# A change to a kernel

A Trainium2 kernel in raw Bass. Each change is traced through the code before it is run; then its result is given, and at the end why.

## The inputs

From the reference program:

~~~python
kernel_name = 'mk_prb_d1_jaxref_r8_335738'
_drawn_inputs = setup_inputs
def setup_inputs(seed: int=0):
    np.random.seed(seed)
    _w = jnp.asarray
    def _L0_attn_setup():
        import jax, jax.numpy as jnp
        import numpy as np
        B, T = (4, 256)
        D_MODEL = 128
        N_HEADS = 8
        HEAD_DIM = 32
        KV_LRANK = 64
        def _orthogonalize_per_head(w):
            chunks = w.reshape(N_HEADS, HEAD_DIM, D_MODEL)
            def ns(m):
                A = m @ m.T
                Bm = 1.5 * jnp.eye(HEAD_DIM, dtype=m.dtype) - 0.5 * A
                return Bm @ m
            return jax.vmap(ns)(chunks).reshape(w.shape)
        key = jax.random.key(seed)
        ks = jax.random.split(key, 6)
        def lin(k, out_dim, in_dim):
            bound = 1.0 / np.sqrt(in_dim)
            return jax.random.uniform(k, (out_dim, in_dim), jnp.float32, -bound, bound)
        Wq = _orthogonalize_per_head(lin(ks[0], N_HEADS * HEAD_DIM, D_MODEL))
        return {'x': jax.random.normal(ks[1], (B, T, D_MODEL), jnp.float32), 'Wq': Wq, 'Wkv_down': lin(ks[2], KV_LRANK, D_MODEL), 'Wk_up': lin(ks[3], N_HEADS * HEAD_DIM, KV_LRANK), 'Wv_up': lin(ks[4], N_HEADS * HEAD_DIM, KV_LRANK), 'Wo': lin(ks[5], D_MODEL, N_HEADS * HEAD_DIM)}
    _L0_attn_in = _L0_attn_setup()
    def _L0_ffn_setup():
        import jax, jax.numpy as jnp
        import numpy as np
        B, T, D, F, E = (4, 256, 128, 512, 8)
        key = jax.random.key(seed)
        k = jax.random.split(key, 7)
        x = jax.random.normal(k[0], (B, T, D), dtype=jnp.float32)
        wr = jax.random.normal(k[1], (D,), dtype=jnp.float32)
        br = jnp.zeros((), dtype=jnp.float32)
        W1 = jax.random.normal(k[2], (E, D, F), dtype=jnp.float32) * 0.02
        b1 = jnp.zeros((E, F), dtype=jnp.float32)
        W2 = jax.random.normal(k[3], (E, F, D), dtype=jnp.float32) * 0.02
        b2 = jnp.zeros((E, D), dtype=jnp.float32)
        return {'x': x, 'wr': wr, 'br': br, 'W1': W1, 'b1': b1, 'W2': W2, 'b2': b2}
    _L0_ffn_in = _L0_ffn_setup()
    _d = {'L0_attn_x': _L0_attn_in['x'], 'L0_attn_Wq': _L0_attn_in['Wq'], 'L0_attn_Wkv_down': _L0_attn_in['Wkv_down'], 'L0_attn_Wk_up': _L0_attn_in['Wk_up'], 'L0_attn_Wv_up': _L0_attn_in['Wv_up'], 'L0_attn_Wo': _L0_attn_in['Wo'], 'L0_ffn_wr': _L0_ffn_in['wr'], 'L0_ffn_br': _L0_ffn_in['br'], 'L0_ffn_W1': _L0_ffn_in['W1'], 'L0_ffn_b1': _L0_ffn_in['b1'], 'L0_ffn_W2': _L0_ffn_in['W2'], 'L0_ffn_b2': _L0_ffn_in['b2']}
    _x0 = _d['L0_attn_x']
    _d['L0_attn_x'] = jax.random.normal(jax.random.fold_in(jax.random.key(seed), 1), (32, 256, 128), dtype=_x0.dtype)
    del _x0
    return _d
def setup_inputs(seed=0):
    import zlib
    import numpy as np
    out = dict(_drawn_inputs(seed))
    spreads = {'L0_ffn_b1': (0.0, 0.8), 'L0_ffn_b2': (0.0, 0.8)}
    factors = {'L0_attn_Wq': 7.008,
     'L0_attn_Wkv_down': 4.32,
     'L0_attn_Wk_up': 6.992,
     'L0_attn_Wv_up': 4.04,
     'L0_attn_Wo': 4.083,
     'L0_ffn_wr': 6.754,
     'L0_ffn_W1': 8.0,
     'L0_ffn_W2': 8.0}
    for name, (base, spread) in spreads.items():
        noise = np.random.default_rng([zlib.crc32(name.encode()), seed]).standard_normal(out[name].shape)
        drawn = base * np.exp(spread * noise) if base else spread * noise
        out[name] = jnp.asarray(drawn.astype(out[name].dtype))
    for name, factor in factors.items():
        out[name] = (out[name] * factor).astype(out[name].dtype)
    return out
~~~

## The kernel

This version passes the check below. Parts that the changes do not touch are left out, as marked.

~~~python
from contextlib import ExitStack
import concourse.bass as bass
from concourse import mybir
P = 128
F32 = mybir.dt.float32
F16 = mybir.dt.float16
I32 = mybir.dt.int32
ALU = mybir.AluOpType
ACT = mybir.ActivationFunctionType
AX = mybir.AxisListType
WS = 16.0
EPS = 1e-5
def attention_moe_block(nc, x, wqT, wkvd, wkupT, wvupT, woT, wr, br, W1, b1T, W2, b2, out):
    B, T, D = x.shape
    HD = 32
    NH = wqT.shape[1] // HD
    R = wkvd.shape[0]
    E, _, F = W1.shape
    NTOK = B * T
    NC = NTOK // P
    SB = 4 * P
    NSB = NTOK // SB
    HG = 4
    NG = NH // HG
    NU = NSB * NG
# ... lines 26 to 32 stand in the diff
    W1E = 2 * F + 8
    WE = W1E + 2 * F
    SCALE = float(HD) ** -0.5
# ... lines 36 to 39 left out
    xsort = nc.dram_tensor("xsort", (NT * P, D), F32).ap()
    ysort = nc.dram_tensor("ysort", (NT * P, D), F32).ap()
    wsplit = nc.dram_tensor("wsplit", (E, P, WE // 2), F32).ap()
    with ExitStack() as ctx:
        def sb(name, shape, dt):
            return ctx.enter_context(nc.sbuf_tensor(name, shape, dt))
        def sem(name):
            return ctx.enter_context(nc.semaphore(name))
        acc = sb("acc", [P, NC, D], F32)
        xn_all = sb("xn_all", [P, NC, D], F32)
        wf32 = xn_all[:, :, :].rearrange("p c d -> p (c d)")
# ... lines 51 to 53 left out
        stk = sb("stk", [P, 4, 2, HG, SB], F16)
# ... lines 55 to 64 left out
        wk_s = sb("wk_s", [D, 2, NH * HD], F16)
        wv_s = sb("wv_s", [D, 2, NH * HD], F16)
        wo_s = sb("wo_s", [P, NG, D], F32)
# ... lines 68 to 74 stand in the diff
        route = sb("route", [P, 184], F32)
        b2s = sb("b2s", [P, D], F16)
        pos = sb("pos", [P, NC], I32)
        texp = sb("texp", [P, 88], I32)
# ... lines 79 to 86 left out
        wq_f, wkup_f, wvup_f = prob_f[:, 1024:1280], prob_f[0:R, 1280:1536], prob_f[0:R, 1536:1792]
        wkvd_f = prob_f[0:R, 1792:1920]
# ... lines 89 to 92 left out
        lnb = padd_f[:, 384:384 + NC * 6].rearrange("p (s c) -> p s c", c=NC)
        ones16 = padd_f[0:16, 768:768 + SB // 2].bitcast(F16)
        keys, kf, kgt, ef = (padd_f[:, 1024 + 64 * i:1088 + 64 * i] for i in range(4))
# ... lines 96 to 101 stand in the diff
        cum = oT_f[:, 1536:2048].rearrange("p (e c) -> p e c", e=E)
        place = rinv[:, :, :].rearrange("p a t -> p (a t)")
        ct_e, iota_t, tsum = route[:, 0:8], route[:, 8:96], route[:, 96:184]
# ... lines 105 to 109 left out
        cmp = xTh[:, 0:1408].bitcast(F32).rearrange("p (t e) -> p t e", e=E)
# ... lines 111 to 115 left out
        hh = split[:, 0, :, :]
        hl = split[:, 1, :, :]
# ... lines 118 to 123 stand in the diff
        sp_small = sem("sp_small")
        sp_x0 = [sem(f"sp_x0_{i}") for i in range(4)]
        sp_x = [sem(f"sp_x{i}") for i in range(4)]
        sp_zero = sem("sp_zero")
# ... lines 128 to 133 stand in the diff
        act_cast = sem("act_cast")
        dve_set = sem("dve_set")
        pe_fold = sem("pe_fold")
# ... lines 137 to 140 left out
        dve_ln = sem("dve_ln")
# ... lines 142 to 151 left out
        dve_rt = sem("dve_rt")
# ... lines 153 to 155 left out
        pe_v = sem("pe_v")
        act_qh = sem("act_qh")
        act_kh = sem("act_kh")
        dve_ql = sem("dve_ql")
# ... lines 160 to 166 stand in the diff
        act_mT = sem("act_mT")
        sp_mrow = sem("sp_mrow")
# ... lines 169 to 178 left out
        pool_scat = [sem(f"pool_scat{i}") for i in range(2)]
        sp_ld = [sem(f"sp_ld{i}") for i in range(2)]
        sp_st = [sem(f"sp_st{i}") for i in range(2)]
        pe_fT = sem("pe_fT")
        dve_fTh = sem("dve_fTh")
        sp_b1 = sem("sp_b1")
        sp_w1 = [sem(f"sp_w1_{i}") for i in range(NB)]
# ... lines 186 to 195 left out
        def experts_of(first, count, engine):
            return nc.values_load_multi_w_load_instructions(
                texp[0:1, first + 2:first + 2 + count], engines=[engine], min_val=0, max_val=E - 1,
                skip_runtime_bounds_check_because="a count of 0 to 8 experts, limited to 7 on the chip")[1]
# ... lines 200 to 203 left out
        def _(sp):
# ... lines 205 to 210 left out
            def load_x(q):
                sp.dma_start(acc_of(q * NC // 4, NC // 4), rows_of(x_rows, q * NC // 4, NC // 4)).then_inc(sp_x[q], 16)
            load_x(1)
            for dst, src in ((wq_f, wqT), (wkvd_f, wkvd), (wkup_f, wkupT), (wvup_f, wvupT),
# ... lines 215 to 217 left out
                sp.dma_start(dst, src).then_inc(sp_small, 16)
            load_x(2)
            load_x(3)
            def load_weights(e):
# ... lines 222 to 234 stand in the diff
            def load_stack(v, k):
                def part(row, side, src):
                    sp.dma_start(stk[row:row + 32, k % 4, side, :, :], split[:, k % 2, src, :]
                                 ).then_inc(sp_stk[k % 4], 16)
                sp.wait_ge(act_qh, v + 1)
                part(64, 1, 1)
                part(0, 1, 1)
                sp.wait_ge(dve_ql, v + 1)
                part(32, 1, 3)
                sp.wait_ge(act_kh, v + 1)
                part(64, 0, 2)
                part(32, 0, 2)
                sp.wait_ge(dve_kl, v + 1)
                part(0, 0, 0)
            def store_out(s, chunk, row):
# ... lines 250 to 260 stand in the diff
                    s = u - NU // 2 - 2
# ... lines 262 to 283 stand in the diff
                             ).then_inc(sp_ld[g % 2], 16)
            def store_group(g):
                sp.wait_ge(dve_y, 4 * g + 4)
                sp.dma_start(ysort[4 * P * g:4 * P * (g + 1), :].rearrange("(c p) d -> p c d", p=P),
                             ys[:, 4 * (g % 2):4 * (g % 2) + 4, :]).then_inc(sp_st[g % 2], 16)
            def load_w1(t, e):
# ... lines 290 to 339 stand in the diff
            with sp.Fori(NIT // 2 + 1, NIT - 1) as it:
                body(it, 1, False, False)
# ... lines 342 to 344 left out
            sp.wait_ge(sp_out, 16 * NSB)
        @block.gpsimd
        def _(pool):
            c = [0]
            def step(ins):
                c[0] += 1
                ins.then_inc(pool_const, 1)
                pool.wait_ge(pool_const, c[0])
            step(nc.gpsimd.memset(ident[:], 0.0))
            step(nc.gpsimd.affine_select(out=ident[:], in_=ident[:], compare_op=ALU.not_equal, fill=1.0,
                                         base=0, pattern=[[-1, P]], channel_multiplier=1))
            step(nc.gpsimd.tensor_copy(ident16[:], ident[:]))
# ... lines 357 to 363 stand in the diff
            step(nc.gpsimd.iota(iota_ei, pattern=[[1, E]], base=0, channel_multiplier=0))
            step(nc.gpsimd.iota(iota_ti, pattern=[[1, 88]], base=-2, channel_multiplier=0))
            step(nc.gpsimd.tensor_copy(iota_e, iota_ei))
            step(nc.gpsimd.tensor_copy(iota_t, iota_ti))
            def norm(s):
                pool.wait_ge(dve_ln, s // 4 + 1)
                for ch in (4 * s + 2, 4 * s + 3):
                    ins = nc.gpsimd.tensor_scalar(xn_all[:, ch, :], acc[:, ch, :], lnb[:, 3, ch:ch + 1],
                                                  lnb[:, 4, ch:ch + 1], ALU.mult, ALU.add)
                ins.then_inc(pool_xn, 1)
            def weights_low(e):
                pool.wait_ge(act_w, e + 1)
                nc.gpsimd.tensor_tensor(
                    wblk[e % 3][:, :, 1, :], wstage[e % 4].rearrange("p (b n) -> p b n", b=8),
                    wblk[e % 3][:, :, 0, :], ALU.subtract).then_inc(pool_lo, 1)
            def router_weights():
                pool.wait_ge(sp_small, 16 * 10)
# ... lines 381 to 400 left out
            def hidden_low(t, k):
                pool.wait_ge(dve_hh, t + 1)
                nc.gpsimd.tensor_tensor(hl[:, k, :], h32[:, k % 2, :], hh[:, k, :], ALU.subtract).then_inc(pool_hl, 1)
            def hidden_lows():
# ... lines 405 to 413 stand in the diff
                    in_=xn_all[:, j, :], in_offset=None).then_inc(pool_scat[g % 2], 16)
            def gather(s, i):
# ... lines 416 to 418 left out
                nc.gpsimd.indirect_dma_start(
                    out=yg[:, s % 2, i, :], out_offset=None, in_=ysort,
                    in_offset=bass.IndirectOffsetOnAxis(ap=pos[:, j:j + 1], axis=0)
                ).then_inc(pool_g[s % 2], 16)
# ... lines 423 to 429 stand in the diff
                        pool.wait_ge(sp_st[par], 16 * NT // 8)
                done = 0
# ... lines 432 to 448 left out
        def _(act):
            n = [0]
            def cast(dst, src, scale):
                n[0] += 1
                nc.scalar.activation(dst, src, ACT.Copy, scale=scale).then_inc(act_cast, 1)
            def norm(s):
                for ch in (4 * s, 4 * s + 1):
                    ins = nc.scalar.activation(xn_all[:, ch, :], acc[:, ch, :], ACT.Identity,
                                               scale=lnb[:, 3, ch:ch + 1], bias=lnb[:, 4, ch:ch + 1])
                ins.then_inc(act_xn, 1)
            def evac(s):
                act.wait_ge(pe_xT, s + 1)
                nc.scalar.activation(xTh[:, s * SB:(s + 1) * SB], bank[2 + s % 3], ACT.Copy).then_inc(act_xTh, 1)
            def expert_weights(e):
                act.wait_ge(sp_w[e % 4], 32 * (e // 4 + 1))
                if e >= 3:
                    act.wait_ge(sp_ws[e % 3], 32 * (e // 3))
                nc.scalar.activation(wblk[e % 3][:, :, 0, :], wstage[e % 4].rearrange("p (b n) -> p b n", b=8),
                                     ACT.Copy, scale=WS)
                nc.scalar.activation(wstage[e % 4], wstage[e % 4], ACT.Copy, scale=WS).then_inc(act_w, 1)
            def q_high(v, k, b=6):
# ... lines 470 to 473 left out
                nc.scalar.activation(split[:, k % 2, 1, :], bank[b], ACT.Copy,
                                     scale=1.0 / WS).then_inc(act_qh, 1)
            def k_high(v, k, b=7):
# ... lines 477 to 480 left out
                nc.scalar.activation(split[:, k % 2, 2, :], bank[b], ACT.Copy,
                                     scale=1.0 / WS).then_inc(act_kh, 1)
            def root(q):
                cols = slice(q * NC // 4, (q + 1) * NC // 4)
                act.wait_ge(dve_var, q + 1)
                nc.scalar.activation(lnb[:, 2, cols], lnb[:, 1, cols], ACT.Sqrt).then_inc(act_sd, 1)
            def v_copy(v, k):
                act.wait_ge(pe_v, v + 1)
                if not isinstance(v, int) or v >= 4:
                    act.wait_ge(pe_pv, v * 2 - 4 - 2 * (k % 2))
                nc.scalar.activation(vt[:, (k // 2) % 2, 2 * (k % 2):2 * (k % 2) + 2, :].rearrange("p a c -> p (a c)"),
                                     bank[6], ACT.Copy, scale=1.0 / WS).then_inc(act_v, 1)
            def exp(u, n, first):
# ... lines 494 to 497 left out
                nc.scalar.activation(prob[:, bb, h, :, :].rearrange("p a c -> p (a c)"), bank[2 + n % 2],
                                     ACT.Exp, scale=SCALE).then_inc(act_exp, 1)
            def recip(b, par):
# ... lines 501 to 503 left out
                nc.scalar.activation(lnl[:], bank[4 + par][:, T:2 * T], ACT.Ln).then_inc(act_ln, 1)
# ... lines 505 to 507 left out
                nc.scalar.activation(rinv[:, par, :], lnl[:], ACT.Exp, scale=-1.0).then_inc(act_rinv, 1)
            def max_T(w, b=4):
                act.wait_ge(pe_mT, w + 1)
                if not isinstance(w, int) or w > 0:
# ... lines 512 to 521 stand in the diff
                    if qk:
                        q_high(u + 3, k + 3)
# ... lines 524 to 530 left out
                    if nxt:
                        max_T(u + 1)
# ... lines 533 to 543 stand in the diff
                    act.wait_ge(pool_hl, t - 1)
                b1 = w1_f[:, t % NB, F:F + FC]
# ... lines 546 to 549 left out
                ins.then_inc(act_h32, 1)
            root(0)
# ... lines 552 to 564 stand in the diff
                    cast(b1c[:], b1c[:], WS)
                    cast(b2s[0:E, :], b2_f[0:E, :], WS)
                    cast(b2s[32:32 + E, :], b2_f[32:32 + E, :], WS)
# ... lines 568 to 597 stand in the diff
            for t in range(NT):
                hidden_out(t)
# ... lines 600 to 603 left out
            for bb in range(2):
                recip(2 * NU - 2 + bb, bb)
# ... lines 606 to 611 stand in the diff
            V.memset(b2s[:], 0.0).then_inc(dve_set, 1)
            c = [0]
            def step(ins):
                c[0] += 1
                ins.then_inc(dve_keys, 1)
                dve.wait_ge(dve_keys, c[0])
            def statistics(s):
                if s < 4:
                    dve.wait_ge(sp_x0[s], 16)
                else:
                    dve.wait_ge(sp_x[s // 4], 16)
                for ch in range(4 * s, 4 * s + 4):
                    V.bn_stats(stats[:, ch:ch + 1, :], acc[:, ch:ch + 1, :]).then_inc(dve_stat, 1)
            def variance(q):
                ch = slice(q * NC // 4, (q + 1) * NC // 4)
                dve.wait_ge(dve_stat, (q + 1) * NC // 4)
                me, m2e, mo, m2o = (stats[:, ch, i] for i in (1, 2, 4, 5))
                V.tensor_tensor(lnb[:, 5, ch], me, mo, ALU.add).then_inc(dve_stat2, 1)
                V.tensor_tensor(lnb[:, 2, ch], m2e, m2o, ALU.add).then_inc(dve_stat2, 1)
                step(V.tensor_tensor(lnb[:, 0, ch], me, mo, ALU.subtract))
                step(V.tensor_tensor(lnb[:, 1, ch], lnb[:, 0, ch], lnb[:, 0, ch], ALU.mult))
                step(V.tensor_scalar(lnb[:, 1, ch], lnb[:, 1, ch], 0.25, EPS, ALU.mult, ALU.add))
                dve.wait_ge(dve_stat2, 2 * q + 2)
                V.tensor_scalar(lnb[:, 0, ch], lnb[:, 5, ch], 0.5, None, ALU.mult)
                V.scalar_tensor_tensor(lnb[:, 1, ch], lnb[:, 2, ch], 1.0 / D, lnb[:, 1, ch],
                                       ALU.mult, ALU.add).then_inc(dve_var, 1)
            def scale_bias(q):
                ch = slice(q * NC // 4, (q + 1) * NC // 4)
                dve.wait_ge(act_sd, q + 1)
                step(V.reciprocal(lnb[:, 3, ch], lnb[:, 2, ch]))
                dve.wait_ge(dve_var, q + 1)
                V.scalar_tensor_tensor(lnb[:, 4, ch], lnb[:, 0, ch], -1.0, lnb[:, 3, ch],
                                       ALU.mult, ALU.mult).then_inc(dve_ln, 1)
                dve.wait_ge(dve_ln, q + 1)
            def low_T(s):
                dve.wait_ge(act_xTh, s + 1)
                cols = slice(s * SB, (s + 1) * SB)
                V.tensor_tensor(xTl[:, cols], bank[2 + s % 3], xTh[:, cols], ALU.subtract).then_inc(dve_xTl, 1)
# ... lines 650 to 654 left out
            def q_low(v, k, b=6):
                low_part(v, k, dve_ql, act_qh, 1, 3, b)
            def k_low(v, k, b=7):
                low_part(v, k, dve_kl, act_kh, 2, 0, b)
            def low(dst, src, high, scale):
                V.scalar_tensor_tensor(dst, src, scale, high, ALU.mult, ALU.subtract).then_inc(dve_ws, 1)
# ... lines 661 to 667 left out
            def expert_ids(part):
                if part == 0:
                    dve.wait_ge(pool_const, 13)
                    dve.wait_ge(pe_key, NSB)
# ... lines 672 to 676 left out
                else:
# ... lines 678 to 681 left out
                    V.tensor_tensor(oh, ef.unsqueeze(1).broadcast_to([P, E, NC]),
                                    iota_e.unsqueeze(2).broadcast_to([P, E, NC]), ALU.is_equal).then_inc(dve_rt, 1)
            def ranks(part):
                if part == 0:
                    dve.wait_ge(pe_rank, 1)
                    V.tensor_tensor_scan(cum.rearrange("p e c -> p (e c)"), place,
                                         bank[5], 0.0, ALU.mult, ALU.add).then_inc(dve_rank, 1)
# ... lines 689 to 692 left out
                if part == 2:
                    dve.wait_ge(pe_rank, 2)
                    V.tensor_tensor(cum, bank[5].rearrange("p (e c) -> p e c", e=E), cum, ALU.add).then_inc(dve_rank, 1)
# ... lines 696 to 707 left out
                if part == 6:
                    step(V.tensor_tensor(cum, cum, oh, ALU.mult))
# ... lines 710 to 722 stand in the diff
                col = 4 * h + 2 * bb
                if n == 0 and (not isinstance(w, int) or w >= 2):
                    dve.wait_ge(pe_mT, w - 1)
                V.tensor_reduce(negm[:, k % 2, col:col + 2], bank[n % 2].rearrange("p (a c) -> p a c", a=2),
                                AX.X, ALU.max, negate=True).then_inc(dve_max, 1)
            def normalise(b, par, k, s):
# ... lines 729 to 731 left out
                V.tensor_tensor(oT[:, (k // 2) % 2, k % 2, par * T:(par + 1) * T], bank[4 + par][:, 0:T],
                                rinv[:, par, :], ALU.mult).then_inc(dve_on, 1)
# ... lines 734 to 747 left out
            def expert_sum(s, par):
                dve.wait_ge(dve_acc, s + 1)
                dve.wait_ge(pool_g[par], (s - par) * 32 + 64)
# ... lines 751 to 757 stand in the diff
                    qk = not (last and k >= 1)
                    for n in range(8):
# ... lines 760 to 762 left out
                        if f and half == 0:
                            if n < 2:
                                expert_ids(n)
                            if n >= 4 and n < 7:
# ... lines 767 to 774 stand in the diff
                            key_add(u, n - 1)
# ... lines 776 to 789 left out
            def tok_high(t):
                dve.wait_ge(pe_fT, t + 1)
# ... lines 792 to 812 left out
            for s in range(4):
                statistics(s)
            variance(0)
# ... lines 816 to 860 stand in the diff
                tok_low(t)
            finish_unit(NU // 2 - 1)
            dve.wait_ge(sp_stk[1], 96 * (NIT // 2 + 1))
            dve.wait_ge(sp_stk[2], 96 * (NIT // 2 + 1))
# ... lines 865 to 880 left out
            residual(NSB - 1)
            expert_sum(NSB - 1, 1)
# ... lines 883 to 891 stand in the diff
                mm(dst, lh, rl, start=False, stop=False)
                return mm(dst, ll, rh, start=False, stop=True)
# ... lines 894 to 901 left out
            def token_T(s):
                pe.wait_ge(act_xn, s + 1)
                pe.wait_ge(pool_xn, s + 1)
                if s >= 3:
                    pe.wait_ge(dve_xTl, s - 2)
                for i in range(4):
                    ins = nc.tensor.transpose(bank[2 + s % 3][:, i * P:(i + 1) * P], xn_all[:, s * 4 + i, :], ident[:])
                ins.then_inc(pe_xT, 1)
            def token_keys(s):
                pe.wait_ge(dve_xTl, s + 1)
                for c in range(4 * s, 4 * s + 4):
                    toks = slice(c * P, (c + 1) * P)
                    mm(bank[5][:, 6 * c:6 * c + 3], xTh[:, toks], wr_s[:, 0:3], start=True, stop=True)
                    ins = mm(bank[5][:, 6 * c + 3:6 * c + 6], xTl[:, toks], wr_s[:, 0:3], start=True, stop=True)
                ins.then_inc(pe_key, 1)
            def proj_v(v, sbv, k, qdone):
# ... lines 918 to 922 left out
                ins.then_inc(pe_v, 1)
            def scores(w, n, k, wslot_round):
                bb, h = n // 4, n % 4
                s = k % 4
                if n == 0:
                    pe.wait_ge(sp_stk[s], wslot_round * 96 + 96)
                if not (isinstance(w, int) and 8 * w + n < 2):
                    pe.wait_ge(dve_max, 8 * w + n - 1)
                for qc in range(2):
                    t0 = bb * T
                    ins = mm(bank[n % 2][:, qc * T:(qc + 1) * T],
                             stk[0:96, s, 1, h, t0 + qc * P:t0 + (qc + 1) * P],
                             stk[0:96, s, 0, h, t0:t0 + T], start=True, stop=True)
                ins.then_inc(pe_s, 1)
            def scores_T(u, n, k):
# ... lines 938 to 942 left out
                for kc in range(2):
                    t0 = bb * T
# ... lines 945 to 985 left out
            def body(it, half, first, last):
                for k in range(UPI):
# ... lines 988 to 993 left out
                    for n in range(8):
# ... lines 995 to 1015 left out
                        if n == 1 and qk:
                            if f:
                                pe.wait_ge(dve_kl, u + 3)
                            elif half == 1 or not first:
                                pe.wait_ge(dve_acc, it * 2 + k // 2 - 1)
# ... lines 1021 to 1030 left out
            def tok_T(t):
                if t % 4 == 0:
                    pe.wait_ge(sp_ld[t // 4 % 2], t // 8 * 16 + 16)
                nc.tensor.transpose(bank[t % 2][:, 0:P], xs[:, t % 8, :], ident[:]).then_inc(pe_fT, 1)
            def hidden(t):
                pe.wait_ge(sp_w1[t % NB], t // NB * 16 + 16)
# ... lines 1037 to 1045 left out
            def output(t, e):
# ... lines 1047 to 1058 left out
                mm(dst[:, 0:D], sel[:, bass.ds(e, 1), :].squeeze(1), b2s[:], start=False, stop=False)
                ins = mm(dst[:, 0:2 * D], hh[:, k, f], hi_lo, start=False, stop=True)
# ... lines 1061 to 1103 stand in the diff
            pe.wait_ge(dve_rt, 3)
            pe.wait_ge(dve_max, 8 * (NU // 2 - 1) + LEAD + 8)
            tok_T(0)
# ... lines 1107 to 1113 stand in the diff
                ex += experts_of(t, 1, mybir.EngineType.PE)
                if t + 2 < NT:
# ... lines 1116 to 1121 stand in the diff
            output(NT - 1, ex[NT - 1])
            pe.wait_ge(dve_y, NT)
# ... lines 1124 to 1163 left out
~~~

## The check

Each version is built for the chip and then run in the instruction-level simulator with its race detector on. The run must end, and the outputs must be finite and agree with the reference within bounds. A version can fail by a data race, a semaphore race, a deadlock, NaN or inf, wrong values, a read of memory that it has not written, or a refusal by the build. The simulator fills memory that was never written with NaN and refuses most reads of bytes that still belong to an earlier tile.

## Change 1, to the kernel above

~~~diff
--- before.py
+++ after.py
@@ -26,7 +26,8 @@
     UPI = 4
     NIT = NU // UPI
     LEAD = 13
-    WSTEP = (4, 5, 7, 8, 10, 11, 13, 14)
+    WSTEP = (6, 8, 10, 12)
+    EARLY = len(WSTEP)
     FC = F // P
     NT = NC + E
     NB = 7
@@ -68,7 +69,6 @@
         ident = sb("ident", [P, P], F32)
         ident16 = sb("ident16", [P, P], F16)
         ones = sb("ones", [P, P], F32)
-        zrow = sb("zrow", [P, D], F32)
         wr_s = sb("wr_s", [D, 4], F16)
         sel = sb("sel", [P, E, P], F16)
         b1c = sb("b1c", [P, E * FC], F32)
@@ -96,6 +96,7 @@
         ki = padd_f[:, 1280:1344].bitcast(I32)
         iota_ti = padd_f[:, 1472:1560].bitcast(I32)
         oT_f = oT[:, :, :, :].rearrange("p a b c -> p (a b c)")
+        zero = oT_f[:, 0:1024]
         oh = oT_f[:, 1024:1280].bitcast(F16).rearrange("p (e c) -> p e c", e=E)
         earlier = oT_f[:, 1280:1344].bitcast(F16)
         onesh = oT_f[:, 1344:1408].bitcast(F16)
@@ -118,6 +119,9 @@
         w2 = wf[:, 0:E * 2 * F]
         w1 = wf[:, E * 2 * F:E * 2 * F + NB * W1E].rearrange("p (a n) -> p a n", a=NB)
         w1_f = wf32[:, E * F:E * F + NB * W1E // 2].rearrange("p (a n) -> p a n", a=NB)
+        lraw = [wf32[:, 4096 + 1024 * i:5120 + 1024 * i] for i in range(2)]
+        lout = [wf32[:, 6144 + 1024 * i:7168 + 1024 * i] for i in range(2)]
+        lblk = [w.bitcast(F16).rearrange("p (b s n) -> p b s n", b=8, s=2) for w in lout]
         yg = wf[:, 0:2048].bitcast(F32).rearrange("p (a c n) -> p a c n", a=2, c=4)
         psum = ctx.enter_context(nc.psum_tensor("psum", [P, 8, 512], F32))
         bank = [psum[:, i, :] for i in range(8)]
@@ -128,6 +132,10 @@
         sp_w = [sem(f"sp_w{i}") for i in range(4)]
         sp_ws = [sem(f"sp_ws{i}") for i in range(3)]
         sp_wf = sem("sp_wf")
+        sp_lw = [sem(f"sp_lw{i}") for i in range(2)]
+        sp_ls = [sem(f"sp_ls{i}") for i in range(2)]
+        act_lw = sem("act_lw")
+        dve_lw = sem("dve_lw")
         pool_const = sem("pool_const")
         pool_lo = sem("pool_lo")
         act_w = sem("act_w")
@@ -160,7 +168,7 @@
         dve_kl = sem("dve_kl")
         act_v = sem("act_v")
         sp_stk = [sem(f"sp_stk{i}") for i in range(4)]
-        sp_ones = [sem(f"sp_ones{i}") for i in range(2)]
+        sp_ones = sem("sp_ones")
         pe_s = sem("pe_s")
         dve_max = sem("dve_max")
         pe_mT = sem("pe_mT")
@@ -222,13 +230,26 @@
                 sp.dma_start(wstage[e % 4][:, 0:F], W1[e]).then_inc(sp_w[e % 4], 16)
                 sp.dma_start(wstage[e % 4][:, F:2 * F].rearrange("p (c d) -> p c d", c=FC),
                              W2[e].rearrange("(c p) d -> p c d", p=P)).then_inc(sp_w[e % 4], 16)
+            zrows = xsort.rearrange("(p n) d -> p (n d)", p=P)
+            def load_late(e):
+                i = e % 2
+                if e >= EARLY + 2:
+                    sp.wait_ge(dve_lw, e - EARLY - 1)
+                sp.dma_start(lraw[i][:, 0:F], W1[e]).then_inc(sp_lw[i], 16)
+                sp.dma_start(lraw[i][:, F:2 * F].rearrange("p (c d) -> p c d", c=FC),
+                             W2[e].rearrange("(c p) d -> p c d", p=P)).then_inc(sp_lw[i], 16)
+            def store_late(e):
+                i = e % 2
+                sp.wait_ge(dve_lw, e - EARLY + 1)
+                sp.dma_start(wsplit[e, :, 0:F], lout[i][:, 0:F]).then_inc(sp_ls[i], 16)
+                sp.dma_start(wsplit[e, :, W1E // 2:], lout[i][:, F:2 * F]).then_inc(sp_ls[i], 16)
             def store_weights(e):
                 sp.wait_ge(pool_lo, e + 1)
                 sp.dma_start(wsplit[e, :, 0:F], wout_f[e % 3][:, 0:F]).then_inc(sp_ws[e % 3], 16)
                 sp.dma_start(wsplit[e, :, W1E // 2:], wout_f[e % 3][:, F:2 * F]).then_inc(sp_ws[e % 3], 16)
-            def store_zeros(i):
-                rows = xsort[9 * P * i:9 * P * (i + 1), :].rearrange("(c p) d -> p c d", p=P)
-                sp.dma_start(rows, zrow[:].unsqueeze(1).broadcast_to([P, 9, D])).then_inc(sp_zero, 16)
+            def store_zeros(first, count):
+                for i in range(first, first + count):
+                    sp.dma_start(zrows[:, i * 1024:(i + 1) * 1024], zero).then_inc(sp_zero, 16)
             def load_max(w, k):
                 sp.wait_ge(act_mT, w + 1)
                 sp.dma_start(stk[96:97, k % 4, 1, :, :], mT[0:16, :]).then_inc(sp_mrow, 16)
@@ -250,11 +271,34 @@
                 sp.wait_ge(dve_out, s + 1)
                 sp.dma_start(out_rows[bass.ds(row, SB), :].rearrange("(b p i) d -> p b i d", p=P, i=2),
                              acc[:, bass.ds(chunk, 4), :].rearrange("p (b i) d -> p b i d", i=2)).then_inc(sp_out, 16)
-            def load_w2(e, par, rounds):
-                column = e * F if isinstance(e, int) else sp.snap(e * F)
-                sp.wait_ge(pool_scat[par], 128 * rounds)
-                sp.dma_start(wf32[:, bass.ds(column, F)], wsplit[bass.ds(e, 1), :, W1E // 2:].squeeze(0)
-                             ).then_inc(sp_wf, 16)
+            def load_w2(e):
+                g = 4 + e // 2
+                sp.wait_ge(pool_scat[g % 2], 128 * (g // 2 + 1))
+                if e >= EARLY:
+                    sp.wait_ge(sp_ls[e % 2], 32 * ((e - EARLY) // 2 + 1))
+                sp.dma_start(wf32[:, e * F:(e + 1) * F], wsplit[e, :, W1E // 2:]).then_inc(sp_wf, 16)
+            def early_weights(u):
+                if u == 9:
+                    for par in range(2):
+                        sp.wait_ge(pool_scat[par], 128 * 2)
+                    load_late(EARLY)
+                    load_late(EARLY + 1)
+                if u == 11:
+                    store_late(EARLY)
+                    store_late(EARLY + 1)
+                    load_late(EARLY + 2)
+                    load_late(EARLY + 3)
+                    load_w2(0)
+                    load_w2(1)
+                if u == 12:
+                    load_w2(2)
+                    load_w2(3)
+                if u == 13:
+                    store_late(EARLY + 2)
+                    store_late(EARLY + 3)
+                if u == 14:
+                    load_w2(4)
+                    load_w2(5)
             def body(it, half, first, last):
                 for k in range(UPI):
                     u = unit_of(it, k)
@@ -262,22 +306,16 @@
                     stores = half == 1 and not (first and k < 2)
                     if stores:
                         chunk, row = (s * 4, s * SB) if isinstance(s, int) else (sp.snap(s * 4), sp.snap(s * SB))
-                    zeros = half == 0 and first and k < 2
-                    if zeros:
-                        store_zeros(4 * k)
-                        store_zeros(4 * k + 1)
+                    if half == 0 and u == NU // 2 - 1:
+                        first_tiles()
                     if not (last and k >= 1):
                         load_stack(u + 3, k + 3)
-                    if zeros:
-                        store_zeros(4 * k + 2)
                     if not (last and k == 3):
                         load_max(u + 1, k + 1)
-                    if zeros:
-                        store_zeros(4 * k + 3)
                     if stores:
                         store_out(s, chunk, row)
-                    if half == 0 and k % 2 == 1 and not first:
-                        load_w2(it * 2 - 2 + k // 2, k // 2, it)
+                    if half == 0:
+                        early_weights(u)
             def load_group(g):
                 sp.dma_start(xs[:, 4 * (g % 2):4 * (g % 2) + 4, :],
                              xsort[4 * P * g:4 * P * (g + 1), :].rearrange("(c p) d -> p c d", p=P)
@@ -290,50 +328,59 @@
                 if t >= NB:
                     sp.wait_ge(act_h32, t - NB + 1)
                 sp.dma_start(w1_f[:, t % NB, :], wsplit[bass.ds(e, 1), :, 0:W1E // 2].squeeze(0)).then_inc(sp_w1[t % NB], 16)
-            def experts():
+            def first_tiles():
+                sp.wait_ge(dve_rt, 3)
+                ex.extend(experts_of(0, 8, mybir.EngineType.SP))
+                for i in range(2):
+                    sp.wait_ge(sp_ls[i], 64)
+                for t in range(NB):
+                    load_w1(t, ex[t])
                 for par in range(2):
-                    sp.wait_ge(pool_scat[par], 128 * NIT // 2)
-                sp.wait_ge(pe_v, NU // 2)
+                    sp.wait_ge(pool_scat[par], 128 * 4)
                 load_group(0)
                 load_group(1)
-                load_w2(E - 2, 0, NIT // 2)
-                load_w2(E - 1, 1, NIT // 2)
-                sp.wait_ge(dve_rt, 3)
-                for t0 in range(0, NT, 8):
-                    ex = experts_of(t0, 8, mybir.EngineType.SP)
-                    for t in range(t0, t0 + 8):
-                        load_w1(t, ex[t - t0])
-                        if t % 4 == 0 and t >= 12:
-                            store_group(t // 4 - 3)
-                        if t % 4 == 2 and 6 <= t < NT - 2:
-                            sp.wait_ge(pe_fT, t - 2)
-                            load_group((t + 2) // 4)
+                load_w2(E - 2)
+                load_w2(E - 1)
+            def experts():
+                sp.wait_ge(pe_fT, NB - 3)
+                load_group(2)
+                for t in range(NB, NT):
+                    if t % 8 == 0:
+                        ex.extend(experts_of(t, 8, mybir.EngineType.SP))
+                    load_w1(t, ex[t])
+                    if t % 4 == 0 and t >= 12:
+                        store_group(t // 4 - 3)
+                    if t % 4 == 2 and t < NT - 2:
+                        sp.wait_ge(pe_fT, t - 2)
+                        load_group((t + 2) // 4)
                 for g in range(NT // 4 - 3, NT // 4):
                     store_group(g)
+            ex = []
             for e in range(4):
                 load_weights(e)
             load_stack(0, 0)
+            sp.wait_ge(dve_set, 1)
+            store_zeros(0, 2)
             load_stack(1, 1)
             sp.wait_ge(act_cast, 2)
             sp.dma_start(wsplit[:, :, F:W1E // 2].rearrange("e p c -> p e c"),
                          b1c[:].rearrange("p (e c) -> p e c", e=E)).then_inc(sp_b1, 16)
-            for e in range(E):
-                if e == 6:
-                    sp.wait_ge(pool_const, 9)
-                    for j in range(2):
-                        sp.dma_start(stk[96:97, j, 0, :, :], ones16[4 * j:4 * j + 4, :]).then_inc(sp_ones[0], 16)
-                    load_max(0, 0)
+            store_zeros(2, 2)
+            for e in range(EARLY):
                 store_weights(e)
-                if e < 4:
-                    load_weights(e + 4)
+                if e < 3:
+                    store_zeros(4 + e, 1)
             for i in range(3):
-                sp.wait_ge(sp_ws[i], 32 * len(range(i, E, 3)))
+                sp.wait_ge(sp_ws[i], 32 * len(range(i, EARLY, 3)))
+            sp.wait_ge(pool_const, 8)
+            for j in range(4):
+                sp.dma_start(stk[96:97, j, 0, :, :], ones16[4 * j:4 * j + 4, :]).then_inc(sp_ones, 16)
+            load_stack(2, 2)
+            load_max(0, 0)
+            store_zeros(7, 2)
             sp.wait_ge(sp_b1, 16)
-            for j in range(2, 4):
-                sp.dma_start(stk[96:97, j, 0, :, :], ones16[4 * j:4 * j + 4, :]).then_inc(sp_ones[1], 16)
-            load_stack(2, 2)
             body(0, 0, True, False)
-            with sp.Fori(1, NIT // 2) as it:
+            for it in range(1, NIT // 2):
                 body(it, 0, False, False)
             experts()
             body(NIT // 2, 1, True, False)
@@ -357,7 +404,6 @@
             step(nc.gpsimd.memset(ones[:], 1.0))
             step(nc.gpsimd.memset(ones16, 1.0))
             step(nc.gpsimd.memset(onesh, 1.0))
-            step(nc.gpsimd.memset(zrow[:], 0.0))
             step(nc.gpsimd.memset(earlier, 0.0))
             step(nc.gpsimd.affine_select(out=earlier, in_=earlier, compare_op=ALU.is_gt, fill=-1.0,
                                          base=0, pattern=[[1, P]], channel_multiplier=-1))
@@ -405,9 +451,9 @@
                 with pool.Fori(0, NT // 4) as it:
                     for k in range(4):
                         hidden_low(it * 4 + k, k)
-            def scatter(j):
-                g = j // 8
-                if j % 8 == 0 and g >= 2:
+            def scatter(i):
+                g, j = i // 8, (i + NC // 2) % NC
+                if i % 8 == 0 and g >= 2:
                     pool.wait_ge(pool_scat[g % 2], 128 * (g // 2))
                 nc.gpsimd.indirect_dma_start(
                     out=xsort, out_offset=bass.IndirectOffsetOnAxis(ap=pos[:, j:j + 1], axis=0),
@@ -423,7 +469,7 @@
             for u in range(NU):
                 if u == 2:
                     pool.wait_ge(dve_rt, 2)
-                    pool.wait_ge(sp_zero, 16 * 8)
+                    pool.wait_ge(sp_zero, 16 * 9)
                 if u == NU // 2:
                     hidden_lows()
                     for par in range(2):
@@ -512,10 +558,18 @@
                     act.wait_ge(sp_mrow, 16 * w)
                 nc.scalar.activation(mT[0:16, :], bank[b][:, 0:64].bitcast(F16)[0:16, :],
                                      ACT.Copy).then_inc(act_mT, 1)
+            def late_weights(e):
+                i = e % 2
+                act.wait_ge(sp_lw[i], 32 * ((e - EARLY) // 2 + 1))
+                if e >= EARLY + 2:
+                    act.wait_ge(sp_ls[i], 32)
+                nc.scalar.activation(lblk[i][:, :, 0, :], lraw[i].rearrange("p (b n) -> p b n", b=8),
+                                     ACT.Copy, scale=WS).then_inc(act_lw, 1)
             def body(it, first, last):
                 for k in range(UPI):
                     u = unit_of(it, k)
                     f = first and k == 0
+                    late = {10: EARLY, 12: EARLY + 2}.get(u) if isinstance(u, int) else None
                     qk = not (last and k >= 1)
                     nxt = not (last and k == 3)
                     exp(u, 0, f)
@@ -533,11 +587,15 @@
                     exp(u, 4, f)
                     if not f:
                         recip(u * 2 - 1, 1)
+                    if late is not None:
+                        late_weights(late)
                     exp(u, 5, f)
                     exp(u, 6, f)
                     if nxt:
                         v_copy(u + 1, k + 1)
                     exp(u, 7, f)
+                    if late is not None:
+                        late_weights(late + 1)
             def hidden_out(t):
                 act.wait_ge(pe_h, t + 1)
                 if t >= 2:
@@ -552,13 +610,14 @@
             act.wait_ge(dve_ln, 1)
             norm(0)
             norm(1)
+            norm(2)
+            root(1)
             for s in range(NSB):
-                if s + 2 < NSB:
-                    act.wait_ge(dve_ln, (s + 2) // 4 + 1)
-                    norm(s + 2)
                 evac(s)
-                if s == 0:
-                    root(1)
+                if s + 3 < NSB:
+                    act.wait_ge(dve_ln, (s + 3) // 4 + 1)
+                    norm(s + 3)
+                if s == 1:
                     act.wait_ge(sp_small, 16 * 10)
                     act.wait_ge(dve_set, 1)
                     cast(wq_s[:, 0, :], wq_f, WS)
@@ -568,30 +627,29 @@
                     act.wait_ge(pe_fold, 1)
                     cast(wk_s[:, 0, :], bank[6][:, 0:256], WS)
                     cast(wv_s[:, 0, :], bank[6][:, 256:512], WS)
-                if s == 2:
+                if s == 3:
                     k_high(0, 0)
                     q_high(0, 0)
-                if s == 3:
+                    root(2)
+                if s == 4:
                     k_high(1, 1)
                     q_high(1, 1)
-                if s == 4:
+                if s == 5:
                     v_copy(0, 0)
-                    root(2)
-                if s == 5:
+                if s == 6:
                     k_high(2, 2)
-                if s == 6:
+                    root(3)
+                if s == 7:
                     q_high(2, 2)
-                if s == 8:
-                    root(3)
-                if s == 14:
+                if s == 15:
                     max_T(0, 7)
                 if s in WSTEP:
                     expert_weights(WSTEP.index(s))
             nc.scalar.preload_act_table_set("natural_log_exp_and_others")
-            act.wait_ge(pool_lo, E)
-            act.wait_ge(sp_ws[2], 32 * len(range(2, E, 3)))
+            act.wait_ge(pool_lo, EARLY)
+            act.wait_ge(sp_ws[2], 32 * len(range(2, EARLY, 3)))
             body(0, True, False)
-            with act.Fori(1, NIT // 2) as it:
+            for it in range(1, NIT // 2):
                 body(it, False, False)
             for bb in range(2):
                 recip(NU - 2 + bb, bb)
@@ -606,6 +664,7 @@
         @block.vector
         def _(dve):
             V = nc.vector
+            V.memset(zero, 0.0)
             V.memset(upto[:, 0:1], 0.0)
             V.memset(negm[:], 0.0)
             V.memset(place, 1.0)
@@ -710,13 +769,15 @@
                 if part == 7:
                     step(V.reduce_sum(posf, cum.rearrange("p e c -> p c e"), AX.X))
                     V.tensor_copy(pos[:], posf).then_inc(dve_rt, 1)
-            def tile_experts():
-                dve.wait_ge(pe_v, 6)
-                step(V.tensor_tensor(cmp, ct_e.unsqueeze(1).broadcast_to([P, 88, E]),
-                                     iota_t.unsqueeze(2).broadcast_to([P, 88, E]), ALU.is_le))
-                step(V.reduce_sum(tsum, cmp, AX.X))
-                step(V.tensor_scalar(tsum, tsum, float(E - 1), None, ALU.min))
-                V.tensor_copy(texp[:], tsum).then_inc(dve_rt, 1)
+            def tile_experts(part):
+                if part == 0:
+                    dve.wait_ge(pe_v, 6)
+                    step(V.tensor_tensor(cmp, ct_e.unsqueeze(1).broadcast_to([P, 88, E]),
+                                         iota_t.unsqueeze(2).broadcast_to([P, 88, E]), ALU.is_le))
+                else:
+                    step(V.reduce_sum(tsum, cmp, AX.X))
+                    step(V.tensor_scalar(tsum, tsum, float(E - 1), None, ALU.min))
+                    V.tensor_copy(texp[:], tsum).then_inc(dve_rt, 1)
             def row_max(w, n, k):
                 dve.wait_ge(pe_s, 8 * w + n + 1)
                 bb, h = n // 4, n % 4
@@ -751,7 +812,12 @@
                 a4 = acc[:, bass.ds(s * 4, 4), :]
                 V.scalar_tensor_tensor(a4, yg[:, par, :, :], 1.0 / (WS * WS), a4, ALU.mult, ALU.add
                                        ).then_inc(dve_out, 1)
-            def body(it, half, first, last, experts=False):
+            def late_low(e):
+                i = e % 2
+                dve.wait_ge(act_lw, e - EARLY + 1)
+                V.scalar_tensor_tensor(lblk[i][:, :, 1, :], lraw[i].rearrange("p (b n) -> p b n", b=8), WS,
+                                       lblk[i][:, :, 0, :], ALU.mult, ALU.subtract).then_inc(dve_lw, 1)
+            def body(it, half, first, last):
                 for k in range(UPI):
                     u = unit_of(it, k)
                     f = first and k == 0
@@ -767,8 +833,15 @@
                                 ranks(n - 4)
                         if first and half == 0 and k == 1 and 1 <= n < 6:
                             ranks(n + 2)
-                        if experts and k == 3 and n == 0:
-                            tile_experts()
+                        if half == 0 and isinstance(u, int):
+                            if u in (10, 12) and n == 7:
+                                late_low(EARLY + u - 10)
+                            if u in (11, 13) and n == 2:
+                                late_low(EARLY + u - 10)
+                            if u == 13 and n in (4, 6):
+                                tile_experts(n // 2 - 2)
+                            if u == 1 and n == 2:
+                                dve.wait_ge(sp_zero, 16 * 9)
                         if n == 0 and not f and not (last and k == 3):
                             key_add(u - 1, 7, 2 - half)
                         if last and k >= 2 and n > 0:
@@ -816,45 +889,44 @@
             scale_bias(0)
             for s in range(4, 8):
                 statistics(s)
+            variance(1)
+            scale_bias(1)
             for s in range(NSB):
                 low_T(s)
                 if s == 0:
-                    variance(1)
+                    statistics(8)
+                    statistics(9)
                 if s == 1:
-                    scale_bias(1)
                     weight_lows()
-                    statistics(8)
+                    statistics(10)
                 if s == 2:
-                    statistics(9)
-                    statistics(10)
+                    statistics(11)
+                    variance(2)
+                if s == 3:
                     k_low(0, 0)
                     q_low(0, 0)
-                if s == 3:
-                    statistics(11)
+                    scale_bias(2)
+                    statistics(12)
+                if s == 4:
                     k_low(1, 1)
                     q_low(1, 1)
-                    variance(2)
-                if 5 <= s < 13:
-                    row_max(0, s - 5, 0)
+                    statistics(13)
                 if s == 5:
-                    scale_bias(2)
-                    statistics(12)
-                    k_low(2, 2)
-                if s == 6:
-                    statistics(13)
-                    q_low(2, 2)
-                if s == 7:
                     statistics(14)
                     statistics(15)
                     variance(3)
-                if s == 9:
+                if 6 <= s < 14:
+                    row_max(0, s - 6, 0)
+                if s == 6:
+                    k_low(2, 2)
+                if s == 7:
+                    q_low(2, 2)
                     scale_bias(3)
             for n in range(LEAD - 8):
                 row_max(1, n, 1)
             body(0, 0, True, False)
-            with dve.Fori(1, NIT // 2 - 1) as it:
+            for it in range(1, NIT // 2):
                 body(it, 0, False, False)
-            body(NIT // 2 - 1, 0, False, False, experts=True)
             key_add(NU // 2 - 1, 7, 2)
             for t in range(2):
                 tok_high(t)
@@ -883,9 +955,6 @@
         @block.tensor
         def _(pe):
             mm = nc.tensor.matmul
-            pe.wait_ge(sp_small, 16 * 10)
-            mm(bank[6][:, 0:256], wkvd_f, wkup_f, start=True, stop=True)
-            mm(bank[6][:, 256:512], wkvd_f, wvup_f, start=True, stop=True).then_inc(pe_fold, 1)
             pe.wait_ge(pool_const, 4)
             def split_mm(dst, lh, ll, rh, rl):
                 mm(dst, lh, rh, start=True, stop=False)
@@ -1061,43 +1130,46 @@
                 ins.then_inc(pe_y, 1)
             token_T(0)
             token_T(1)
-            for s in range(2, NSB):
+            token_T(2)
+            pe.wait_ge(sp_small, 16 * 10)
+            mm(bank[6][:, 0:256], wkvd_f, wkup_f, start=True, stop=True)
+            mm(bank[6][:, 256:512], wkvd_f, wvup_f, start=True, stop=True).then_inc(pe_fold, 1)
+            for s in range(3, NSB):
                 token_T(s)
-                if s == 2:
+                if s == 3:
                     pe.wait_ge(dve_ws, 4)
                     pe.wait_ge(dve_xTl, 1)
                     proj_k(0, 0, 0)
                     proj_q(0, 0, 0)
-                    pe.wait_ge(pool_const, 20)
-                if s == 3:
+                    pe.wait_ge(pool_const, 19)
+                if s == 4:
                     pe.wait_ge(dve_kl, 1)
                     proj_k(1, 0, 1)
                     pe.wait_ge(dve_ql, 1)
                     proj_q(1, 0, 1)
-                if s == 4:
+                if s == 5:
                     proj_v(0, 0, 0, 2)
-                if s == 5:
+                if s == 6:
                     pe.wait_ge(dve_kl, 2)
                     proj_k(2, 1, 2)
-                if s == 6:
+                if s == 7:
                     pe.wait_ge(act_v, 1)
                     proj_q(2, 1, 2)
-                if s == 13:
+                if s == 14:
                     pe.wait_ge(dve_kl, 3)
                     transpose_max(0, 0, 7)
-                token_keys(s - 2)
-                if 4 <= s < 12:
-                    scores(0, s - 4, 0, 0)
-            token_keys(NSB - 2)
-            token_keys(NSB - 1)
+                token_keys(s - 3)
+                if 5 <= s < 13:
+                    scores(0, s - 5, 0, 0)
+            for s in range(NSB - 3, NSB):
+                token_keys(s)
             for n in range(2):
                 scores(1, n, 1, 0)
-            pe.wait_ge(sp_ones[0], 32)
+            pe.wait_ge(sp_ones, 64)
             for n in range(2):
                 scores_T(0, n, 0)
             for n in range(2, LEAD - 8):
                 scores(1, n, 1, 0)
-            pe.wait_ge(sp_ones[1], 32)
             body(0, 0, True, False)
             with pe.Fori(1, NIT // 2) as it:
                 body(it, 0, False, False)
@@ -1107,7 +1179,6 @@
             tok_T(1)
             values(NU - 1, 3, 1, NU // 2)
             sums(NU // 2 - 1, 1, False, 0)
-            pe.wait_ge(sp_wf, 16 * E)
             hidden(0)
             ex = []
             for t in range(NT):
@@ -1116,6 +1187,8 @@
                     tok_T(t + 2)
                 if t + 1 < NT:
                     hidden(t + 1)
+                if t == 2:
+                    pe.wait_ge(sp_wf, 16 * E)
                 if t >= 2:
                     output(t - 2, ex[t - 2])
             output(NT - 2, ex[NT - 2])
~~~

### Trace

1. The diff in order.
- `WSTEP` has four entries and `EARLY` = 4.
- `zrow` goes; `zero = oT_f[:, 0:1024]`.
- `lraw`, `lout`, `lblk` lie in `wf32` columns 4096 to 8191, which are `xn_all` chunks 32 to 63.
- New semaphores are `sp_lw`, `sp_ls`, `act_lw` and `dve_lw`; `sp_ones` becomes one.
- SP gets `load_late`, `store_late`, a new `store_zeros`, a new `load_w2`, `early_weights` and `first_tiles`; its half-0 loop is unrolled.
- Pool loses one constant step and rotates the scatter by `NC // 2`.
- ACT and DVE get `late_weights` and `late_low`; their half-0 loops are unrolled and the prologue is reordered.
- `tile_experts` is split and moved to u = 13.
- PE moves the fold after `token_T(2)`, shifts the prologue by one, and waits `sp_wf` at t == 2.

2. Zero rows. NTOK = 8192, NC = 64, NT = 72. `zrows` has 72 × 128 = 9216 columns, which is 9 × 1024. The calls are (0,2), (2,2), three single ones (4, 5, 6) and (7,2): nine DMAs, 144 increments. Pool waits `16 * 9`. Who writes the source first? `V.memset(zero, 0.0)` precedes the `b2s` memset that increments `dve_set`, and SP waits `dve_set` 1. The Trainium skill describes VectorE's queue as strict FIFO, each next op starting after the pipe empties, so the later increment covers the earlier write.

3. Can `normalise` overwrite `zero` while a store reads it? ACT calls `recip(u * 2 - 1, 1)` only if not f, and the tail handles both batches of the last unit, so unit 0 is normalised within u = 1. DVE waits `sp_zero` 144 at u == 1, n == 2. The exact n of the first `normalise` is in left-out lines. The other `oT_f` names begin at 1024, outside `zero`.

4. Constant counts. Removing `zrow` gives ones 4, ones16 5, onesh 6, earlier 7, its select 8, then two iotas and two copies up to 12. SP's `pool_const` 8 covers `ones16`; PE's 19 replaces 20. DVE keeps `dve.wait_ge(pool_const, 13)`. Is that unreachable? The count reaches 19, so it is met one step later than the iotas and still covers them.

5. Prologue order. ACT runs norms 0 to 2, then `root(1)`, needing `dve_var` 2; DVE now runs `variance(1)` before `low_T(0)`. `norm(4)`, after `evac(1)`, needs `dve_ln` 2, given by the early `scale_bias(1)`. `norm(8)`, after `evac(5)`, needs `dve_ln` 3: variance(2) at DVE s == 2, root(2) at ACT s == 3, scale_bias(2) at DVE s == 3. `norm(12)`, after `evac(9)`, needs 4: variance(3) at s == 5, root(3) at ACT s == 6, scale_bias(3) at s == 7. No cycle appears.

6. The fold. ACT's casts at s == 1 wait `pe_fold`; PE issues it after `token_T(2)`, which needs only norm 2. `weight_lows` at DVE s == 1 then feeds PE's `dve_ws` 4 at s == 3, before `proj_q` can overwrite bank 6. Scores at s = 5 to 12 pair with `row_max` at s = 6 to 13: `scores(0,2)` at s = 7 needs `dve_max` 1, made at DVE s = 6.

7. Early weights. ACT splits experts 0 to 3 at s = 6, 8, 10, 12. Expert 3 reuses wblk 0 and waits `sp_ws[0]` 32, posted by `store_weights(0)`. SP's closing counts over range(i, 4, 3) are 64, 32, 32. The Pool caller of `weights_low` is left out; nothing printed shows a fixed count of 8.

8. Scatter and aliasing. With j = (i + 32) % 64, groups 0 to 3 read chunks 32 to 63 and groups 4 to 7 read chunks 0 to 31. At u == 9 SP waits both `pool_scat` for 256, so groups 0 to 3 have completed before `load_late(4)` overwrites chunks 32 to 47. ACT first writes `lout`, chunks 48 to 63, after `sp_lw`, hence after the same wait. `load_w2(e)` writes chunks 4e to 4e+3 and waits group 4 + e // 2: e = 0 needs 384 on parity 0, e = 2 needs 384 on parity 1, e = 7 needs 512 on parity 1. All match. Pool's pacing in half 0 is left out.

9. The late pipeline. ACT at u = 10 does experts 4 and 5, DVE at u = 10 n = 7 and u = 11 n = 2. SP at u = 11 waits `dve_lw` 1 and 2, stores, and reloads raw slots for 6 and 7, whose reads have ended. ACT at u = 12 waits `sp_lw` 64 and `sp_ls` 32. Could the 32 be filled by expert 6's stores? Those wait `dve_lw` 3, which follows ACT's own wait, so no. At u = 14 `load_w2(4)` waits `sp_ls[0]` 32 after the u = 13 stores were issued; the value was already 32 then. Both operands of `late_low` are SBUF tensors on VectorE, which is legal.

10. Does this deadlock? DVE at u = 11, n = 2 waits for ACT's end of unit 10. Scores run 13 ahead, so PE's unit-10 score needs are met by maxima DVE has already produced. SP's `load_late` needs no later unit, apart from the unseen Pool pacing. At u == 15 `first_tiles` needs `dve_rt` 3 from DVE u = 13, whose lead reaches unit 15, and that stack was loaded at SP u = 12. That closes.

11. `first_tiles` memory. `w1_f` covers columns 4096 to 4096 + 7 × 516 = 7708, over `lraw` and `lout`. SP waits `sp_ls` 64 on both slots, so every store of `lout` has finished and every raw read came before it. Both scatters at 512 precede `load_group`. `texp` is read after `dve_rt` 3.

12. The removed `sp.wait_ge(pe_v, NU // 2)`. It stood before `load_group(0)`, so `xs` presumably overlays something projections read; its definition is left out. At the new place `load_max(15)` proves PE reached unit 14, so `proj_v` through 14 is finished; 15 is not proved. Only the last super-block of the half, columns 3584 to 4095, would remain exposed, and no printed line puts `xs` there. This stays the riskiest point.

13. Expert loop. Tiles 0 to 6 are loaded early; `experts` starts with `pe_fT` 4 and group 2, as t = 6 did, and `load_w1(7)` uses ex[7]; t = 8 extends the list. `sp_wf` 128 is waited at t == 2, before `output(0)`, the first W2 reader.

14. Weighing: counts, aliases and orders on the printed lines close. The riskiest access is the early `load_group` into `xs`, covered in print only by `load_max(15)` and `dve_rt` 3; a race there is possible but not shown. The forecast is that the version passes.

Verdict before the run: it passes the check (chance of passing: 66 in 100).

### Result

The version passed the check. It also gave the right result on a Trainium2 chip.

## Why change 1 passed

A near version deadlocked:

~~~text
DeadlockException: Deadlock detected!
simulate(): machine quiescent with 8 timeline(s) still parked — deadlock:
  Core 0: PE waits for SP, SP waits for ACT, ACT waits for PE.
  The program has branches, so an instruction said to be still to come may never run.
  Core 0: PE is stuck at I-7881 (Matmult, kernel.py:1101): sp_ld0 (Sem177) is 16 and must be >= 32. SP I-507 (DMACopy, kernel.py:320) would add 16, but comes 2 instructions after I-13589, where SP is stuck; 6 more instructions would add to it.
[cut]
~~~

From that version to this one:

~~~diff
--- before.py
+++ after.py
@@ -343,4 +343,6 @@
                 load_w2(E - 1)
             def experts():
+                sp.wait_ge(pe_fT, NB - 3)
+                load_group(2)
                 for t in range(NB, NT):
                     if t % 8 == 0:
@@ -349,5 +351,5 @@
                     if t % 4 == 0 and t >= 12:
                         store_group(t // 4 - 3)
-                    if t % 4 == 2 and 6 <= t < NT - 2:
+                    if t % 4 == 2 and t < NT - 2:
                         sp.wait_ge(pe_fT, t - 2)
                         load_group((t + 2) // 4)
~~~

The easiest break was the load of group 2. The passing version issues tiles 0 to 6 in `first_tiles`, so `experts` starts at `range(NB, NT)`, t = 7. Loading group (t + 2) // 4 at t % 4 == 2 would give group 2 only at t = 6, which no longer runs. The lines `sp.wait_ge(pe_fT, NB - 3)` and `load_group(2)` replace that trip.

The near version lacks them. Its first group load in the loop is group 3 at t = 10, on the other semaphore. `tok_T(8)` waits `sp_ld[0]` for 8 // 8 * 16 + 16 = 32, and only group 0 had added, so the message reads 16. PE does `tok_T(8)` before `hidden(7)`, so `act_h32` stops at 7. SP at t = 14 needs `act_h32` 8 in `load_w1`, two instructions before group 4's load: PE, SP and ACT wait in a ring. The even groups 6 to 16 are the "6 more". That SP's stuck instruction is this `load_w1` is likely, not named.

`pe_fT` 4 also means tiles 0 to 3 have been read from the slots that group 2 overwrites. The rule comes from the code's counts and the message.

The trace in hindsight. The forecast was right. Step 13 decided it: `pe_fT` 4 and group 2 "as t = 6 did", though without following what its absence would do.

Step 2 is false in "each next op starting after the pipe empties": the skill page says an op that is not held starts earlier, and that the DRAIN is not a data-visibility fence. The pass does not settle that point by itself. Step 8 is also inexact: `load_late(4)` overwrites only chunks 32 to 39, and `load_late(5)` overwrites 40 to 47; the same wait precedes both, so its conclusion stands.

Steps 3, 7, 8, 10 and 12 lean on left-out lines: the first `normalise`, the `weights_low` caller, Pool pacing and the definition of `xs`. The check's pass settles step 12's `xs` doubt for the simulator's race detector; the run on the chip gave the right result.

To carry over. When the first trips of a loop are moved into an earlier helper, list every action keyed to the trip index that those trips carried, and check that each is still issued once, against the consumer's semaphore count.
